# A change to a kernel

A Trainium2 kernel in raw Bass. Each change is traced through the code before it is run; then its result is given, and at the end why.

## The kernel

This version passes the check below. Parts that the changes do not touch are left out, as marked.

~~~python
from contextlib import ExitStack
import math
import concourse.bass as bass
from concourse import mybir
F32 = mybir.dt.float32
F32R = mybir.dt.float32r
I32 = mybir.dt.int32
ALU = mybir.AluOpType
ACT = mybir.ActivationFunctionType
AX = mybir.AxisListType
P = 128
D = 256
# ... lines 13 to 16 left out
NSTEP = NTOK // STEP
# ... lines 18 to 23 left out
HT = 6
HREST = HID - (HT - 1) * P
H1, D1 = 16, 16
# ... lines 27 to 29 left out
MT = 14
# ... lines 31 to 34 left out
SCALE1 = D1 ** -0.5
# ... lines 36 to 44 left out
NST = NG * NSTEP
# ... lines 46 to 113 left out
def stage_first(nc, a, sh, s0, xn_dram, g_dram, wgu_dram, wd_dram, w1_dram, wp_dram):
    wg_in, wu_in, wd_in, scale_in, scale_rest_in, sd_in = (a[k] for k in ("wg", "wu", "wd", "scale", "scale_rest", "sd"))
    STEPS = (2, 3, 0, 1)
    L = HT * NSTEP
    NHID, NRAW, NSPLIT = 3, 4, 3
# ... lines 119 to 122 left out
    for i in range(len(PIECES)):
        PIECE_AT.setdefault(min(3 + i * 20 // len(PIECES), L - 2), []).append(i)
# ... lines 125 to 127 left out
    with ExitStack() as ctx:
# ... lines 129 to 146 left out
        U = [n.ps(f"up{i}") for i in range(2)]
# ... lines 148 to 169 left out
        with nc.Block() as block:
            @block.sync
            def _(sp):
# ... lines 173 to 217 left out
                for K in range(3, L):
# ... lines 219 to 241 left out
            def _(pool):
# ... lines 243 to 250 left out
                for K in range(L):
# ... lines 252 to 265 left out
            def _(act):
# ... lines 267 to 295 left out
                for K in range(L):
# ... lines 297 to 324 left out
            def _(dve):
# ... lines 326 to 389 left out
                for K in range(L):
                    si, k = divmod(K, HT)
                    dve.wait_ge(S["act_ready"], K + 1)
                    dve.scalar_tensor_tensor(out=act_g[:, K % 2, :], in0=U[K % 2][:, :], scalar=scale[:, k, 1:2],
# ... lines 394 to 418 left out
            def _(pe):
# ... lines 420 to 427 left out
                def up(K):
# ... lines 429 to 436 left out
                    for i, bank in ((0, G[K % 2]), (1, U[K % 2])):
# ... lines 438 to 462 left out
                for K in range(L):
# ... lines 464 to 469 left out
                down(L - 2)
                down(L - 1)
                keep_busy(pe, G[1], ones[:, 0:P], ones[:, :], 18)
def stage_attention0(nc, a, sh, s0, l1, xn_dram, g_dram, w1_dram, wp_dram, wgu_dram):
    UN = 2 * HG
    N = NST * UN
    NJ = 4
# ... lines 477 to 485 left out
        before = [(FIRST[u], own)] if 0 <= own < NST else []
        after = []
# ... lines 488 to 494 left out
    SLOTS = [(st, u) for st in range(-1, NST + 1) for u in range(UN if st < NST else 3)]
    ORDER = [job for slot in SLOTS for part in slot_jobs(*slot) for job in part]
# ... lines 497 to 521 left out
    with ExitStack() as ctx:
# ... lines 523 to 558 left out
        with nc.Block() as block:
# ... lines 560 to 643 left out
            def _(pool):
# ... lines 645 to 674 left out
                for st, u in SLOTS:
# ... lines 676 to 693 left out
            def _(act):
# ... lines 695 to 719 left out
                for st, u in SLOTS:
# ... lines 721 to 742 left out
            def _(dve):
# ... lines 744 to 802 left out
                for st, u in SLOTS:
# ... lines 804 to 840 left out
            def _(pe):
# ... lines 842 to 903 left out
                        if n >= 2:
                            pe.wait_ge(S["out_free"], n // 2)
                        pe.wait_ge(S["job_free"], JOB["v3", d] + 1)
                    for kc in range(2):
                        vv = [v[:, d % 2, s, 2 * bb + kc, h * DV:(h + 1) * DV] for s in range(2)]
                        pp = [pt[:, n % 2, s, kc * SEQ:(kc + 1) * SEQ] for s in range(2)]
                        i = product(pe, PO[:, bb * SEQ:(bb + 1) * SEQ], vv, pp, kc == 0, kc == 1)
                    i.then_inc(S["pv_done"], 1)
                def rest(bank, count):
                    keep_busy(pe, bank, sh.wh[:, W_O:W_O + P], sh.wh[:, W_O:W_O + 512], count)
                for st, u in SLOTS:
                    n = UN * st + u
                    first, second = slot_jobs(st, u)
                    if n == -1:
                        rest(PO, 8)
                    if 0 <= n + 1 < N:
                        scores(n + 1)
                    for job in first:
                        do_job(job)
                    if n == N - 1:
                        pe.wait_ge(S["exp_ready"], N - 1)
                        rest(PS[(N - 2) % 2], 7)
                    if 0 <= n < N:
                        turn(n)
                    if n == -2:
                        rest(PO, 8)
                    if n == N + 1:
                        rest(PS[(N - 2) % 2], 5)
                    for job in second:
                        do_job(job)
                    if 0 <= n - 1 < N:
                        values(n - 1)
                rest(PS[(N - 2) % 2], 9)
def stage_layer1(nc, sh, l1, wgu_dram, wd_dram, ct_dram, qs_dram, ks_dram, out):
    N = BATCH * H1
    L = MT * NSTEP
    NJ, NPS, NSTK, NGU, ND, NCB, NHID = 3, 1, 4, 3, 3, 3, 3
    PER_LOAD = 2
    SLOTS = range(-H1, N + 5)
    T, Q, V, S_, P_, LOG, CMB, GU, DH = 4, 12, 12, 4, 12, 20, 4, 12, 6
    COST = {"T": T, "Q0": Q, "Q1": Q, "V": V, "P0": P_, "P1": P_, "L": LOG, "C": CMB, "g": GU // 2, "G": GU // 2, "u": GU // 2, "U": GU // 2, "D0": DH, "D1": DH}
    UNIT, SLOT_GOAL, EARLY_GOAL = 10, 28.7, 18
    def X_AT(m):
        return (8, 9) if m == 0 else (8, 10)
    def attn_jobs(n):
        b, u = divmod(n, H1)
        jobs = []
        if b + 1 < BATCH and u in (0, 1, 5):
            jobs.append((("Q0", "Q1", None, None, None, "V")[u], b + 1))
        if u == 3 and b + 2 < BATCH:
            jobs.append(("T", b + 2))
        if u in (3, 4) and b >= 1:
            jobs.append((f"P{u - 3}", b - 1))
        if b + 1 < BATCH and u in X_AT(b + 1):
            jobs.append((f"X{X_AT(b + 1).index(u)}", b + 1))
        s, r = divmod(n + 12, 2 * H1)
        if r in (0, 7 if s == 0 else 5) and 0 <= s < NSTEP:
            jobs.append(("L" if r == 0 else "C", s))
        return jobs
    def cost(job):
        return COST[job[0]] if job[0] in COST else S_
    PIECES = [x for K in range(L + 2) for x in (("g", K), ("G", K), ("D0", K - 2), ("u", K), ("U", K), ("D1", K - 2))
              if x[1] >= 0 and not (K >= L and x[1] == K)]
    ITEMS, left, credit = {}, list(PIECES), 0.0
    for n in SLOTS:
        ITEMS[n] = attn_jobs(n)
        if n >= -12:
            credit += (SLOT_GOAL - UNIT if n >= 0 else EARLY_GOAL) - sum(cost(j) for j in ITEMS[n])
            if left and left[0][0] in "GU":
                credit -= cost(left[0])
                ITEMS[n] = [left.pop(0)] + ITEMS[n]
            while left and (credit >= cost(left[0]) / 2 or n == SLOTS[-1]):
                credit -= cost(left[0])
                ITEMS[n] = ITEMS[n] + [left.pop(0)]
    for s in range(NSTEP):
        items = ITEMS[2 * H1 * s - 12]
        first = items.index(("L", s))
        behind = [i for i, x in enumerate(items) if i > first and x[0][0] not in "Dgu"]
        last = behind[2] if len(behind) > 2 else len(items)
        items[first:last] = [("l", s)] + items[first + 1:last] + [("L", s)]
# ... lines 984 to 990 stand in the diff
    SUM_AT = {AT["D1", MT * (s + 1) - 1] + 1: s for s in range(NSTEP)}
    MERGE_AT = {max(n + 2, 2 * H1 * (s + 1) + 6) + 2 * i: (s, i) for n, s in SUM_AT.items() for i in range(4)}
    def halves(n):
        k = (len(ITEMS[n]) + 1) // 2
        return ITEMS[n][:k], ITEMS[n][k:]
    def step_of(K):
        return divmod(K, MT)
    def is_shared(K):
        return K % MT < NSH
    def routed_before(K):
        s, k = step_of(K)
        return s * ME + max(k - NSH, 0)
    def shared_before(K):
        s, k = step_of(K)
        return s * NSH + min(k, NSH)
    def experts(t):
        first, last = t * P // I1, (t * P + P - 1) // I1
        return [(e, max(e * I1 - t * P, 0), min((e + 1) * I1 - t * P, P)) for e in range(first, last + 1)]
    CB_COUNT, at = [], [0] * NCB
    for j in range(ME * NSTEP):
        at[j % NCB] += 16 * len(experts(j % ME))
        CB_COUNT.append(at[j % NCB])
    with ExitStack() as ctx:
        n_ = Names(nc, ctx, "l1_")
        x1, ident, w, wp, pt, wgu, xt = sh.x1, sh.ident, l1.w, l1.wp, l1.pt, l1.wgu, l1.xt
        s1 = n_.sb("s1", [P, 2, TT, D])
        xs = n_.sb("xs", [P, 2, 2, KC, STEP], F32R)
        qk, sqr = n_.sb("qk", [P, TB, 2 * D]), n_.sb("sqr", [P, TB, 2 * D])
        ss, rq, tq, three_halves = (n_.sb(s, [P, 4 * H1]) for s in ("ss", "rq", "tq", "three_halves"))
        tqk = n_.sb("tqk", [P, 2, 2, 2, SEQ], F32R)
        zq, sk = n_.sb("zq", [P, 2, NSTK, SEQ], F32R), n_.sb("sk", [P, NSTK, SEQ], F32R, shift=OFF)
        vc = n_.sb("vc", [P, 2, TB, H1, D1], F32R)
        vp = n_.sb("vp", [P, TB, VG, VBLK], F32R, shift=OFF)
        pr = n_.sb("pr", [P, 3, 2, SEQ])
        ot = n_.sb("ot", [P, 2, VG, SEQ], F32R, shift=OFF)
        nb, sm, ri = (n_.sb(s, [P, 3, 2]) for s in ("nb", "sm", "ri"))
        gt, ga = n_.sb("gt", [P, 2, STEP]), n_.sb("ga", [P, 2, STEP])
        gz = n_.sb("gz", [P, STEP])
        hid = n_.sb("hid", [P, NHID, 2, STEP], F32R, shift=OFF)
        wd = n_.sb("wd", [P, ND, 2, D], F32R)
        cb = n_.sb("cb", [P, NCB, STEP])
        lg, eq, oh, oh2 = (n_.sb(s, [P, TT, E]) for s in ("lg", "eq", "oh", "oh2"))
        m1 = n_.sb("m1", [P, TT])
        ct = n_.sb("ct", [E, STEP])
        y, yt = n_.sb("y", [P, 2, 2 * D]), n_.sb("yt", [P, 2, 2 * D])
        PJ = [n_.ps(f"job{i}") for i in range(NJ)]
        PS = [n_.ps(f"score{i}") for i in range(NPS)]
        PT = n_.ps("turn")
        PO = n_.ps("out")
        Y = [n_.ps(f"down{i}") for i in range(2)]
        job_free = [n_.sem(f"job_free{i}") for i in range(NJ)]
        gu_in = l1.gu_in
        zq_in, sk_in = ([n_.sem(f"{s}_in{i}") for i in range(NSTK // PER_LOAD)] for s in ("zq", "sk"))
        tqk_out = [n_.sem(f"tqk_out{i}") for i in range(2)]
        d_in, cb_in = ([n_.sem(f"{s}_in{i}") for i in range(3)] for s in ("d", "cb"))
        ct_stored = [n_.sem(f"ct_stored{i}") for i in range(2)]
        S = {s: n_.sem(s) for s in (
            "own", "consts", "zeroed", "vp_zeroed", "job_full", "xs_hi", "v_hi", "spread",
            "sq_ready", "ms_ready", "newton", "scaled", "weighted", "turned_hi",
            "score_full", "max_ready", "exp_ready", "sum_inv", "norm_ready", "turn_full", "turn_hi", "turn_free",
            "pv_done", "out_hi", "out_free", "tanh_ready", "gate_done", "cmul", "hid_hi", "hid_lo", "down_done",
            "lg_exp", "cm_ready", "y_ready", "y_tanh", "y_act", "gated", "merged", "last_merged", "stored")}
        def wait_free(engine, item):
            i = JOB[item]
            engine.wait_ge(job_free[i % NJ], i // NJ + 1)
        def wait_full(engine, item):
            engine.wait_ge(S["job_full"], JOB[item] + 1)
        def stack_of(i):
            return i % (NSTK // PER_LOAD)
        def bank_of(item):
            return PJ[JOB[item] % NJ] if item in JOB else None
        def free_of(item):
            return job_free[JOB[item] % NJ]
        def tokens(m, t):
            at = (m % 2) * SEQ + t * P
            return slice(at, at + P)
        def wait_merged(engine, s):
            engine.wait_ge(S["merged"], 2 * s + 2)
        with nc.Block() as block:
            @block.sync
            def _(sp):
                def load_gu(K):
                    if K >= NGU:
                        sp.wait_ge(S["job_full"], JOB["U", K - NGU] + 1)
                    sp.dma_start(wgu[:, K % NGU].bitcast(F32), wgu_dram[K % MT]).then_inc(gu_in[K % NGU], 16)
                def load_d(K):
                    if K >= ND:
                        sp.wait_ge(S["down_done"], 2 * (K - ND) + 2)
                    sp.dma_start(wd[:, K % ND].bitcast(F32), wd_dram[K % MT]).then_inc(d_in[K % ND], 16)
                def store_combine(s):
                    wait_free(sp, ("C", s))
                    if s >= 2:
                        sp.wait_ge(S["cmul"], ME * (s - 1))
                    sp.dma_start(ct_dram[s % 2], ct[:, :]).then_inc(ct_stored[s % 2], 16)
                    sp.wait_ge(ct_stored[s % 2], 16 * (s // 2 + 1))
                def load_cb(K):
                    s, k = step_of(K)
                    j = routed_before(K)
                    if j >= NCB:
                        sp.wait_ge(S["cmul"], j - NCB + 1)
                    for e, lo, hi in experts(k - NSH):
                        sp.dma_start(cb[lo:hi, j % NCB, :], ct_dram[s % 2, e:e + 1, :].broadcast_to([hi - lo, STEP]))\
                          .then_inc(cb_in[j % NCB], 16)
                def store_stack(m, half):
                    wait_free(sp, (f"X{half}", m))
                    for low in range(2):
                        sp.dma_start(qs_dram[m % 2, half, :, :, low].rearrange("h d p n -> (h d) p n"), tqk[:, half, 0, low, :].bitcast(F32))                           .then_inc(tqk_out[half], 16)
                        sp.dma_start(ks_dram[m % 2, half, :, low].rearrange("h d p n -> h (d p) n"), tqk[:, half, 1, low, :].bitcast(F32))                           .then_inc(tqk_out[half], 16)
                def load_stack(i):
                    pair = i * PER_LOAD
                    m, p = divmod(pair, H1 // 2)
                    at = slice(pair % NSTK, pair % NSTK + PER_LOAD)
                    if p % 4 == 0:
                        sp.wait_ge(tqk_out[p // 4], 16 * 4 * (m + 1))
                    if pair >= NSTK:
                        sp.wait_ge(S["score_full"], 2 * (pair + PER_LOAD - NSTK))
                    half, j = divmod(p, 4)
                    for h in range(2):
                        own = qs_dram[m % 2, half, h, :, :, j:j + PER_LOAD].rearrange("d c p n -> (d c) (p n)")
                        sp.dma_start(zq[64 * h:64 * h + 64, h, at, :].bitcast(F32).rearrange("r p n -> r (p n)"),
                                      own.unsqueeze(0).broadcast_to([2, 2 * D1, PER_LOAD * SEQ])).then_inc(zq_in[stack_of(i)], 16)
                    own = ks_dram[m % 2, half, :, :, :, j:j + PER_LOAD].rearrange("h c d p n -> (h c d) (p n)")
                    sp.dma_start(sk[:, at, :].bitcast(F32).rearrange("r p n -> r (p n)"),
                                  own.unsqueeze(1).broadcast_to([4 * D1, 2, PER_LOAD * SEQ])).then_inc(sk_in[stack_of(i)], 16)
                def transfers(n):
                    m, u = n // H1 + 1, n % H1
                    if m < BATCH and u - 1 in X_AT(m):
                        store_stack(m, X_AT(m).index(u - 1))
                    if n % (2 * PER_LOAD) == 0 and 0 <= n // (2 * PER_LOAD) + 1 < N // (2 * PER_LOAD):
                        load_stack(n // (2 * PER_LOAD) + 1)
                def store(s):
                    for i in range(2):
                        if (s, i) == (NSTEP - 1, 1):
                            sp.wait_ge(S["last_merged"], 1)
                        else:
                            sp.wait_ge(S["merged"], 2 * s + i + 1)
                        sp.dma_start(out[s, i * 2 * P:(i + 1) * 2 * P].rearrange("(t p) d -> p t d", p=P),
                                     x1[:, s * TT + 2 * i:s * TT + 2 * i + 2, :]).then_inc(S["stored"], 16)
                for K in range(L + 1):
                    for n in STACK_AT[K]:
                        transfers(n)
                    if 2 <= K < L:
                        load_gu(K)
                    if K >= 1:
                        load_d(K - 1)
                    s, k = step_of(K)
                    if k == NSH + 1 and s < NSTEP:
                        store_combine(s)
                    if K >= 1 and not is_shared(K - 1):
                        load_cb(K - 1)
                    if K >= 26 and (K - 26) % MT == 0:
                        store((K - 26) // MT)
                store(NSTEP - 1)
                sp.wait_ge(S["stored"], 32 * NSTEP)
            @block.gpsimd
            def _(pool):
                def pow_x(m):
                    pool.wait_ge(l1.ve_ready, m + 1)
                    pool.tensor_tensor(l1.rs[:, :], l1.ve[:, :], l1.mhalf[:, :], ALU.pow).then_inc(l1.rs_ready, 1)
                def root_rms(m, i):
                    if i == 0:
                        pool.wait_ge(S["ms_ready"], m + 1)
                    k = m * 12 + 4 * i
                    pool.tensor_tensor(tq[:, :], rq[:, :], rq[:, :], ALU.mult).then_inc(S["newton"], 1)
                    pool.wait_ge(S["newton"], k + 1)
                    pool.tensor_tensor(tq[:, :], tq[:, :], ss[:, :], ALU.mult).then_inc(S["newton"], 1)
                    pool.wait_ge(S["newton"], k + 2)
                    pool.tensor_tensor(tq[:, :], three_halves[:, :], tq[:, :], ALU.subtract).then_inc(S["newton"], 1)
                    pool.wait_ge(S["newton"], k + 3)
                    pool.tensor_tensor(rq[:, :], rq[:, :], tq[:, :], ALU.mult).then_inc(S["newton"], 1)
                    if i < 2:
                        pool.wait_ge(S["newton"], k + 4)
                def weigh(m):
                    pool.wait_ge(S["scaled"], m + 1)
                    pool.tensor_tensor(qk[:, :, 0:D], qk[:, :, 0:D], sh.nqk[:, :].unsqueeze(1).broadcast_to([P, TB, D]), ALU.mult)\
                        .then_inc(S["weighted"], 1)
                def spread(m, a):
                    if a == 0:
                        wait_free(pool, ("V", m))
                        pool.wait_ge(S["v_hi"], m + 1)
                    if m == 0 and a == 0:
                        pool.wait_ge(S["vp_zeroed"], 1)
                    if m >= 1:
                        pool.wait_ge(S["pv_done"], H1 * (m - 1) + 4 * a + 4)
                    for part in range(2):
                        to = vp[:, :, a, :].rearrange("p t (e w) -> p t e w", w=VSTRIDE)[:, :, :, part * D1:(part + 1) * D1]
                        i = pool.tensor_copy(to, vc[:, part, :, 4 * a:4 * a + 4, :])
                    i.then_inc(S["spread"], 1)
                def normalise(n):
                    pool.wait_ge(S["sum_inv"], n + 1)
                    e = pr[:, n % 3]
                    pool.tensor_tensor(e, e, ri[:, n % 3, :].unsqueeze(2).broadcast_to([P, 2, SEQ]), ALU.mult)\
                        .then_inc(S["norm_ready"], 1)
                def combine(K):
                    j = routed_before(K)
                    wait_free(pool, ("U", K))
                    pool.wait_ge(cb_in[j % NCB], CB_COUNT[j])
                    pool.tensor_tensor(ga[:, K % 2, :], ga[:, K % 2, :], cb[:, j % NCB, :], ALU.mult).then_inc(S["cmul"], 1)
                def hid_lo(K):
                    pool.wait_ge(S["hid_hi"], K + 1)
                    pool.tensor_tensor(hid[:, K % NHID, 1, :], ga[:, K % 2, :], hid[:, K % NHID, 0, :], ALU.subtract).then_inc(S["hid_lo"], 1)
                def gate_out(s, i):
                    yy = y[:, i, :].rearrange("p (t d) -> p t d", t=2)
                    pool.wait_ge(S["y_act"], 2 * s + i + 1)
                    wait_free(pool, ("P1", 2 * s + i))
                    pool.tensor_tensor(yy, yy, s1[:, s % 2, 2 * i:2 * i + 2, :], ALU.mult).then_inc(S["gated"], 1)
                def merge(s, i):
                    at = slice(s * TT + 2 * i, s * TT + 2 * i + 2)
                    yy = y[:, i, :].rearrange("p (t d) -> p t d", t=2)
                    pool.wait_ge(S["gated"], 2 * s + i + 1)
                    pool.tensor_tensor(x1[:, at, :], x1[:, at, :], yy, ALU.add).then_inc(S["merged"], 1)
                pool.memset(three_halves[:, :], 1.5).then_inc(S["consts"], 1)
                pool.wait_ge(S["consts"], 1)
                pool.wait_ge(l1.xn_ready, 2)
                pool.memset(vp[:, :, :, :].bitcast(F32), 0.0).then_inc(S["vp_zeroed"], 1)
                for n in SLOTS:
                    b, u = divmod(n, H1)
                    if b + 1 < BATCH:
                        if u in (3, 4, 5):
                            root_rms(b + 1, u - 3)
                        if u == 7:
                            weigh(b + 1)
                        if u in (6, 11, 15):
                            spread(b + 1, (u - 6 + 1) // 5)
                    if u == 2 and 0 <= b < BATCH:
                        spread(b, 3)
                    if u == 15 and 0 <= b + 1 and b + 3 < BATCH:
                        pow_x(b + 3)
                    if n in MERGE_AT and MERGE_AT[n][0] < NSTEP - 1:
                        s, i = MERGE_AT[n]
                        (merge if i % 2 else gate_out)(s, i // 2)
                    if 0 <= n + 1 < N:
                        normalise(n + 1)
                    for K in HID_AT[n]:
                        hid_lo(K)
# ... lines 1226 to 1231 left out
            def _(act):
                def job_out(item):
# ... lines 1234 to 1255 left out
                    elif name == "C":
# ... lines 1257 to 1294 left out
                def hid_hi(K):
                    if is_shared(K):
                        wait_free(act, ("U", K))
# ... lines 1298 to 1307 left out
                for n in SLOTS:
# ... lines 1309 to 1313 left out
                    if r == 1 and 0 <= s < NSTEP:
                        wait_free(act, ("L", s))
# ... lines 1316 to 1329 left out
            def _(dve):
# ... lines 1331 to 1343 left out
                def job_out(item):
# ... lines 1345 to 1374 left out
                    elif name == "L":
# ... lines 1376 to 1394 left out
                    elif name == "U":
# ... lines 1396 to 1403 left out
                def sum_squares(m):
                    dve.wait_ge(S["sq_ready"], (m + 1) * TB)
                    own(dve.tensor_reduce(ss[:, :].rearrange("p (g q) -> p g q", q=4), sqr[:, :, :].rearrange("p t (g d q) -> p (t g) q d", d=D1, q=4), AX.X, ALU.add))
                    own(dve.tensor_scalar(ss[:, :], ss[:, :], 0.5 / D1, RMS_EPS / 2, ALU.mult, ALU.add))
                    dve.tensor_scalar(rq[:, :].bitcast(I32), ss[:, :].bitcast(I32), -0.5, ROOT_BITS, ALU.mult, ALU.add)\
                       .then_inc(S["ms_ready"], 1)
                def scale_rows(m):
# ... lines 1411 to 1413 left out
                    dve.tensor_tensor(qk[:, :, :].rearrange("p t (g d q) -> p (t g) d q", d=D1, q=4),
                                      qk[:, :, :].rearrange("p t (g d q) -> p (t g) d q", d=D1, q=4),
                                      rq[:, :].rearrange("p (g q) -> p g q", q=4).unsqueeze(2).broadcast_to([P, 16, D1, 4]), ALU.mult).then_inc(S["scaled"], 1)
# ... lines 1417 to 1419 left out
                def routing(s, part):
# ... lines 1421 to 1436 left out
                    else:
# ... lines 1438 to 1440 left out
                        if s >= 1:
                            wait_full(dve, ("C", s - 1))
# ... lines 1443 to 1460 left out
                for n in SLOTS:
# ... lines 1462 to 1502 left out
                if SLOTS[-1] in SUM_AT:
                    y_act(SUM_AT[SLOTS[-1]])
# ... lines 1505 to 1511 left out
            def _(pe):
                def do_item(item):
                    name, m = item
                    if name[0] == "D":
# ... lines 1516 to 1518 left out
                        pe.wait_ge(d_in[m % ND], 16 * (m // ND + 1))
                        if k == 0 and s >= 1:
                            pe.wait_ge(S["y_ready"], 2 * (s - 1) + half + 1)
                        wh, wl = (wd[:, m % ND, q, :] for q in range(2))
# ... lines 1523 to 1574 left out
                    elif name == "C":
# ... lines 1576 to 1578 left out
                    else:
# ... lines 1580 to 1584 left out
                        if name == "g":
                            pe.wait_ge(gu_in[m % NGU], 16 * (m // NGU + 1))
                        a = g * 2 * P + c * P
                        i = product(pe, bank[:, :], [wgu[:, m % NGU, q, a:a + P] for q in range(2)],
# ... lines 1589 to 1633 left out
                for n in SLOTS:
# ... lines 1635 to 1647 left out
def program(nc, a, out):
# ... lines 1649 to 1655 left out
    qs = nc.dram_tensor("qs_scratch", [2, 2, 2, D1, 2, 4, SEQ], F32, kind="Internal").ap()
    ks = nc.dram_tensor("ks_scratch", [2, 2, 2, 2, D1, 4, SEQ], F32, kind="Internal").ap()
# ... lines 1658 to 1673 left out
def head_columns(w):
    import numpy as np
    qk = w[0:2 * D].reshape(2, 2, 4, 2, D1, D).transpose(0, 1, 3, 4, 2, 5).reshape(2 * D, D)
    return np.concatenate([qk, w[2 * D:]])
def proj_rows(w):
    import numpy as np
    rows = [[(VG * a + p // (2 * D1)) * D1 + p % D1 for p in range(P)] for a in range(VG)]
# ... lines 1681 to 1745 left out
~~~

## The check

Each version is built for the chip and then run in the instruction-level simulator with its race detector on. The run must end, and the outputs must be finite and agree with the reference within bounds. A version can fail by a data race, a semaphore race, a deadlock, NaN or inf, wrong values, a read of memory that it has not written, or a refusal by the build. The simulator fills memory that was never written with NaN and refuses most reads of bytes that still belong to an earlier tile.

## Change 1, to the kernel above

~~~diff
--- before.py
+++ after.py
@@ -984,7 +984,7 @@
     AT = {item: n for n in SLOTS for item in ITEMS[n]}
     ORDER = [("T", 0)] + [item for n in SLOTS for item in ITEMS[n] if item[0][0] not in "Dgul"]
     JOB = {item: i for i, item in enumerate(ORDER)}
-    OPENS = [AT["D1", K - 1 - ND] if K > ND else AT["U", K] - 2 for K in range(L + 1)]
+    OPENS = [AT["U", K - NGU] if K >= NGU else SLOTS[0] for K in range(L + 1)]
     STACK_AT = [[n for n in SLOTS if (OPENS[K - 1] if K else SLOTS[0] - 1) < n <= (OPENS[K] if K < L else SLOTS[-1])] for K in range(L + 1)]
     U_AT = {n: [K for K in range(L) if AT["U", K] == n] for n in SLOTS}
     HID_AT = {n: [K for K in range(L) if AT["U", K] + 1 == n] for n in SLOTS}
~~~

### Trace

1. The diff has one hunk, one line: `OPENS`. `OPENS[K]` was the slot of `D1` for K-4 when K > 3, else `AT["U", K] - 2`; it becomes the slot of `U` for K-3 when K >= 3, else `SLOTS[0]`. It feeds only `STACK_AT`, hence the place in the SP program of `transfers(n)` (`store_stack`, `load_stack`): tensors `tqk`, `qs_dram`, `ks_dram`, `zq`, `sk`; semaphores `tqk_out`, `zq_in`, `sk_in`. No buffer, count or shape changes.

2. Are the indices legal? At K = L, `AT["U", L-3]` exists. `AT["U", .]` never decreases, and the `STACK_AT` ranges run from `SLOTS[0]` to `SLOTS[-1]`, so each slot's transfers are still issued once, in slot order. Closed by `(OPENS[K] if K < L else SLOTS[-1])`.

3. What does SP wait for between transfers? Iteration K runs `transfers`, then `load_gu(K)`, which waits for U(K-3), then `load_d(K - 1)`, whose wait `2 * (K - ND) + 2` with argument K-1 needs D1(K-4). The old line put every slot up to D1(K-4) before that wait. In `PIECES`, D1(K-4) follows U(K-2), about a whole K after U(K-3). Slots in (AT U(K-3), AT U(K-2)] therefore now sit in iteration K+1, behind the wait for D1(K-4).

4. Does PE need such a load before D1(K-4)? At slot n (n % 4 == 0), `load_stack(n // 4 + 1)` brings heads n+4 to n+7 into `zq` and `sk`. Pool runs `normalise(n + 1)` in slot n, so scores of head h feed work placed in slot h-1. The answer depends on how many slots U(K-3) to D1(K-4) spans.

5. Build `ITEMS` by hand. Early credit is 18 per slot, later 18.7, each piece costs 6, and a piece enters at credit >= 3 or as a leading G/U. Slot -12 has L (credit -2); -11 takes g0; -10 takes G0 u0 U0; -9 takes g1 G1 u1; -8 takes U1 g2. Slots -1 and 0 end with D0 of 3 and u5 (credit -1.3). Slot 8 ends with U8 at 2.3. Slot 9 has an exact tie at 3, but either branch gives U9 in slot 10 at credit -0.3. Slots 11 to 15 then give U10 in 12, U11 in 14, and G12 and D0 of 10 in 15, credit -2.8.

6. Next comes the second batch, taking BATCH as at least 4 and NSTEP as at least 2 (constants left out, but two steps are implied by the per-step code). Slot 16 has Q0: 3.9, takes u12, -2.1. Slot 17 has Q1: takes U12 as a forced item, -1.4. Slot 18: D1 of 10, g13, G13, -0.7. Slot 19 has T and P0: credit 2.0, nothing. Slot 20 has P1 and L: -11.3, nothing. Slot 21 has V: -4.6, nothing. Slot 22: D0 of 11 and u13, 2.1. Slot 23: U13, D1 of 11, g14.

7. Apply this. `OPENS[15]` = AT U12 = 17 and `OPENS[16]` = AT U13 = 23. Slot 20, with `load_stack(6)` for heads 24 to 27, lies in `STACK_AT[16]`. Before it SP runs `load_d(14)`, waiting `down_done` >= 24, which is D1 of 11 in slot 23. Under the old line `OPENS[15]` was 23, so this load stood ahead of that wait.

8. Are scores(24) issued before D1 of 11? The PE slot body is left out. `normalise(24)` stands in pool slot 23, and the layer-0 PE loop puts `scores(n + 1)` ahead of its first jobs. With a lead of one slot or more, scores(24) precede D1 of 11 on PE. The Trainium skill says, in its tensor-engine page, that matmuls start and complete in program order; D1 cannot overtake. PE waits for `zq_in`/`sk_in` of load 6, SP waits for `down_done`, and the load sits behind SP's wait: a cycle.

9. Does another load fall the same way? Slot 16's `load_stack(5)` (heads 20 to 23) goes in `STACK_AT[15]`, since `OPENS[14]` = 14, behind `load_d(13)` and D1 of 10 in slot 18. That is tight and, with a lead of two or more slots, also circular. The heavy start of a later batch can repeat it.

10. Could a race come first? `load_stack` keeps its `score_full` and `tqk_out` waits and only moves later, so reuse of `zq`, `sk` and the scratch stays guarded.

11. Forecast: SP blocks at `load_d(14)`, or one load earlier, while PE blocks on the stack load behind it, independently of timing. The residual doubt is the unprinted PE order within slot 23 and the unprinted BATCH.

Verdict before the run: it deadlocks (chance of passing: 6 in 100).

### Result

The version deadlocked.

~~~text
DeadlockException: Deadlock detected!
simulate(): machine quiescent with 11 timeline(s) still parked — deadlock:
  Core 0: PE waits for SP, SP waits for PE.
  Core 0: PE is stuck at I-18103 (EventSemaphore, just before kernel.py:1604): l1_zq_in0 (Sem197) is 96 and must be >= 128. SP I-12598 (DMACopy, kernel.py:1110) would add 16, but comes 2 instructions after I-12595, where SP is stuck; 25 more instructions would add to it.
  Core 0: SP is stuck at I-12595 (DMACopy, kernel.py:1079): l1_down_done (Sem241) is 23 and must be >= 24. PE I-18116 (Matmult, kernel.py:1528) would add 1, but comes 12 instructions after I-18103, where PE is stuck; 88 more instructions would add to it.
  Core 0: ACT is stuck at I-14220 (EventSemaphore, just before kernel.py:1282): l1_max_ready (Sem226) is 24 and must be >= 25. DVE I-15852 (TensorReduce, kernel.py:1468) would add 1, but DVE is stuck at it; 103 more instructions would add to it.
  Core 0: PL is stuck at I-13273 (TensorTensor, kernel.py:1182): l1_sum_inv (Sem228) is 24 a
~~~

## Trying a fix

Steps 3, 7 and 8 found it: PE waits on `l1_zq_in0`, 96 of 128, for `load_stack(6)`, while SP waits at `load_d(14)` with `l1_down_done` 23 of 24. Transfers up to D1(K-4) must precede `load_d(K - 1)`; only `load_gu(K)` may run ahead of them.

~~~diff
--- before.py
+++ after.py
@@ -986,5 +986,7 @@
     JOB = {item: i for i, item in enumerate(ORDER)}
     OPENS = [AT["U", K - NGU] if K >= NGU else SLOTS[0] for K in range(L + 1)]
-    STACK_AT = [[n for n in SLOTS if (OPENS[K - 1] if K else SLOTS[0] - 1) < n <= (OPENS[K] if K < L else SLOTS[-1])] for K in range(L + 1)]
+    SENT = [max(OPENS[K], AT["D1", K - 1 - ND] if K > ND else SLOTS[0]) for K in range(L + 1)]
+    STACK_AT = [[n for n in SLOTS if (SENT[K - 1] if K else SLOTS[0] - 1) < n <= (OPENS[K] if K < L else SLOTS[-1])] for K in range(L + 1)]
+    LATE_AT = [[n for n in SLOTS if K < L and max(OPENS[K], SENT[K - 1] if K else OPENS[K]) < n <= SENT[K]] for K in range(L + 1)]
     U_AT = {n: [K for K in range(L) if AT["U", K] == n] for n in SLOTS}
     HID_AT = {n: [K for K in range(L) if AT["U", K] + 1 == n] for n in SLOTS}
@@ -1132,4 +1134,6 @@
                     if 2 <= K < L:
                         load_gu(K)
+                    for n in LATE_AT[K]:
+                        transfers(n)
                     if K >= 1:
                         load_d(K - 1)
~~~

`OPENS` keeps its new bound ahead of `load_gu(K)`; the remaining slots up to D1(K-4) now precede `load_d(K - 1)`, as in the passing version. The two lists issue each slot once and in order. Past the opening iterations, the new order only puts `load_gu(K)`, which waits for U(K-3), before transfers of later slots. The opening iterations stay as in the failing run, which got past them to head 24. No buffer or count changes; a left-out ordering dependency is the small remaining risk. Chance of passing: 93 in 100.

The patched version passed the check.

The run confirms that issuing transfers up to D1(K-4) before `load_d(K - 1)` cures the deadlock; the patched version was not run on a chip. The forecast's "`OPENS` keeps its new bound ahead of `load_gu(K)`" is false: `SENT[14]` is 18, past `OPENS[15]` = 17, and `STACK_AT[K]` is empty for 5 <= K < L. That bound is given up. `load_gu(K)` still runs ahead of the transfers in `LATE_AT[K]`. No line places transfers by what `store_combine` waits for; the version passed the check with that wait as it is.

## Why change 1 failed

On one in-order queue, a load that an engine needs before it can satisfy a wait must stand ahead of that wait. The rule comes from the code and the message. Before the change, `OPENS[K]` was the slot of D1(K-4) for K > 3, the very event that `load_d(K - 1)` waits for. A chip would hang too: the Trainium skill's hang page names unsatisfiable semaphore waits as a usual cause.

The trace in hindsight. Steps 5 to 7 decided it, and their credits and slots hold when recounted. Step 8 joined the cycle but rested on the left-out PE slot body and an inference from `normalise`; the message settles it, since PE stops at the wait for load 6 ahead of the D1 increment. Steps 6 and 7 rested on BATCH of at least 4 and NSTEP of at least 2, which are not printed; the stalled counts agree with them. Step 9 left load 5 open as conditional on a lead of two slots: SP passed `load_d(13)`, so that cycle did not occur. The alternative "or one load earlier" in step 11 is settled as `load_d(14)`.

To carry over. When a change moves loads relative to other waits in the in-order instruction stream of the engine that issues them, list for each wait the loads now behind it, and check whether the engine that must satisfy the wait needs one of those loads first.
